# A change to a kernel

A Trainium2 kernel in Tile for eight cores. Each change is traced through the code before it is run; then its result is given, and at the end why.

## The inputs

From the reference program:

~~~python
kernel_name = 'mk_macaron_d2_jaxref_r8_7d0402'
~~~

The reference program's inputs, by name, type and shape, before any split over the cores:

~~~text
L0_attn_x: bfloat16 [8, 256, 128]
L0_attn_ln_scale: bfloat16 [128]
L0_attn_ln_bias: bfloat16 [128]
L0_attn_W_hidden: bfloat16 [128, 512]
L0_attn_b_hidden: bfloat16 [512]
L0_attn_W_qk: bfloat16 [128, 128]
L0_attn_b_qk: bfloat16 [128]
L0_attn_os_weight: bfloat16 [2, 128]
L0_attn_os_bias: bfloat16 [2, 128]
L0_attn_W_out: bfloat16 [256, 128]
L0_attn_b_out: bfloat16 [128]
L0_ffn_norm_scale: bfloat16 [128]
L0_ffn_w_router: bfloat16 [8, 128]
L0_ffn_w_up: bfloat16 [8, 512, 128]
L0_ffn_w_down: bfloat16 [8, 128, 256]
L1_attn_wq: bfloat16 [128, 64]
L1_attn_bq: bfloat16 [64]
L1_attn_wk: bfloat16 [128, 64]
L1_attn_bk: bfloat16 [64]
L1_attn_wv: bfloat16 [128, 128]
L1_attn_bv: bfloat16 [128]
L1_attn_wo: bfloat16 [128, 128]
L1_attn_bo: bfloat16 [128]
L1_ffn_norm_scale: bfloat16 [128]
L1_ffn_w_router: bfloat16 [8, 128]
L1_ffn_w_up: bfloat16 [8, 704, 128]
L1_ffn_w_down: bfloat16 [8, 128, 352]
~~~

## The kernel

This version passes the check below.

~~~python
import random
import concourse.bass as bass
from concourse import mybir
F32 = mybir.dt.float32
BF = mybir.dt.bfloat16
HF = mybir.dt.float16
ACT = mybir.ActivationFunctionType
ALU = mybir.AluOpType
ENG = mybir.EngineType
P = 128
E = 8
NA = 6
NB = E - NA
ALL = ("core_a", "core_b", "hbm")
class Tile:
    def __init__(self, pool, shape, dt, name, tag=None, bufs=None, real=None, psum=False):
        self.pool, self.shape, self.dt, self.name = pool, list(shape), dt, name
        self.tag, self.bufs, self.real, self.psum = tag, bufs, real, psum
        self.closed = None
        self.hist = []
        self.ops = []
    def __getitem__(self, idx):
        return View(self, [], self.shape, 0, self.shape[1])[idx]
class View:
    def __init__(self, tile, chain, shape, lo, hi):
        self.tile, self.chain, self.shape, self.lo, self.hi = tile, chain, list(shape), lo, hi
    def __getitem__(self, idx):
        it = idx if isinstance(idx, tuple) else (idx,)
        shape, lo, hi = [], self.lo, self.hi
        for d, n in enumerate(self.shape):
            i = it[d] if d < len(it) else slice(None)
            a, b = (i, i + 1) if isinstance(i, int) else i.indices(n)[:2]
            if not isinstance(i, int):
                shape.append(b - a)
            if d == 1 and not self.chain:
                lo, hi = a, b
        return View(self.tile, self.chain + [("get", idx, {})], shape, lo, hi)
    def rearrange(self, pat, **kw):
        lhs, rhs = (p.split() for p in pat.replace("(", " ( ").replace(")", " ) ").split("->"))
        def groups(tok):
            out, cur = [], None
            for x in tok:
                if x == "(":
                    cur = []
                elif x == ")":
                    out.append(cur)
                    cur = None
                elif cur is None:
                    out.append([x])
                else:
                    cur.append(x)
            return out
        size = dict(kw)
        for names, n in zip(groups(lhs), self.shape):
            known = 1
            for x in names:
                known *= size.get(x, 1)
            for x in names:
                if x not in size:
                    size[x] = n // known
        shape = []
        for names in groups(rhs):
            n = 1
            for x in names:
                n *= size[x]
            shape.append(n)
        return View(self.tile, self.chain + [("rearrange", pat, kw)], shape, self.lo, self.hi)
    def unsqueeze(self, d):
        shape = self.shape[:d] + [1] + self.shape[d:]
        return View(self.tile, self.chain + [("unsqueeze", d, {})], shape, self.lo, self.hi)
    def broadcast_to(self, shape):
        return View(self.tile, self.chain + [("broadcast_to", shape, {})], shape, self.lo, self.hi)
    def size(self):
        n = 1
        for x in self.shape[1:]:
            n *= x
        return n
    def ap(self):
        t = self.tile
        if t.real is None:
            kw = {} if t.tag is None else {"tag": t.tag}
            if t.bufs is not None:
                kw["bufs"] = t.bufs
            t.real = t.pool.tile(t.shape, t.dt, name=t.name, **kw)
        v = t.real
        for what, arg, kw in self.chain:
            v = v[arg] if what == "get" else getattr(v, what)(arg, **kw)
        return v if self.chain else v[:]
class Op:
    __slots__ = ("eng", "emit", "cost", "preds", "succs", "prio", "idx", "start", "end", "news", "tiles", "npred", "est", "est0", "bias", "preads", "key")
LAT = {
    ("PE", "ACT"): 197, ("PE", "DVE"): 196, ("PE", "PE"): 0, ("PE", "POOL"): 196,
    ("ACT", "PE"): 175, ("ACT", "DVE"): 150, ("ACT", "ACT"): 170, ("ACT", "POOL"): 150,
    ("DVE", "PE"): 172, ("DVE", "ACT"): 200, ("DVE", "DVE"): 125, ("DVE", "POOL"): 155,
    ("POOL", "PE"): 110, ("POOL", "DVE"): 75, ("POOL", "ACT"): 110, ("POOL", "POOL"): 98,
}
LOOK = 60
NOISE, SEED = 200, 124976
AHEAD = 4000
ENGINES = ("PE", "ACT", "DVE", "POOL")
FIFO_SLOTS = {"gu": 4, "p0": 1, "p1": 1, "px0": 1, "px1": 1, "s": 6, "h": 6}
class Recorder:
    def __init__(self, nc):
        self.nc = nc
        self.sync = nc.sync
        self.bias = 0
        self.after = None
        self.ops = []
        self.vector = Proxy(self, "DVE", nc.vector)
        self.scalar = Proxy(self, "ACT", nc.scalar)
        self.tensor = Proxy(self, "PE", nc.tensor)
        self.gpsimd = Proxy(self, "POOL", nc.gpsimd)
    def load(self, queue, out, src, ready):
        queue.dma_start(out=out.ap(), in_=src)
        op = Op()
        op.eng, op.emit, op.cost, op.est = "DMA", None, 0, ready
        self.add(op, [], [out])
    def add(self, op, reads, writes):
        op.idx, op.bias, op.est0 = len(self.ops), self.bias, op.est
        op.preads = [v.tile for v in reads if v.tile.psum]
        op.preds, op.succs, op.news = {}, [], []
        op.tiles = []
        for v, w in [(v, False) for v in reads] + [(v, True) for v in writes]:
            t = v.tile
            for lo, hi, p, pw in t.hist:
                if p is not op and lo < v.hi and v.lo < hi and (w or pw):
                    raw = pw and not w
                    op.preds[p] = max(op.preds.get(p, 0), 1 if raw else 0)
        for v, w in [(v, False) for v in reads] + [(v, True) for v in writes]:
            v.tile.hist.append((v.lo, v.hi, op, w))
            if not v.tile.ops or v.tile.ops[-1] is not op:
                v.tile.ops.append(op)
            op.tiles.append(v.tile)
        if self.after is not None:
            op.preds.setdefault(self.after, 0)
        self.ops.append(op)
        return op
    def special(self, eng, emit, cost, reads, writes):
        op = Op()
        op.eng, op.emit, op.cost, op.est = eng, emit, cost, 0
        return self.add(op, reads, writes)
    def schedule(self, look, ahead, noise, seed):
        ops = self.ops
        for op in ops:
            op.npred, op.succs, op.est = len(op.preds), [], op.est0
            op.start = op.end = None
            for t in op.tiles:
                t.readers = {}
            for p in op.preds:
                p.succs.append(op)
        def lat(p, q):
            if p.eng == q.eng and not q.preds.get(p):
                return 0
            return LAT.get((p.eng, q.eng), 0)
        for op in reversed(ops):
            op.prio = op.cost + max((s.prio + lat(op, s) for s in op.succs), default=0)
        rng = random.Random(seed)
        for op in ops:
            op.key = op.prio + ahead * op.bias + noise * rng.random()
        slots = {k: [] for k in FIFO_SLOTS}
        placed = set()
        queue = {k: [] for k in FIFO_SLOTS if k != "gu" and k not in "sh"}
        seen = set()
        for op in ops:
            for t in op.tiles:
                if t.tag in queue and id(t) not in seen:
                    seen.add(id(t))
                    queue[t.tag].append(t)
        free = {e: 0.0 for e in ENGINES}
        ready = {e: [] for e in ENGINES}
        order = []
        def release(op):
            for s in op.succs:
                s.npred -= 1
                if s.npred == 0:
                    enter(s)
        def enter(op):
            if op.eng == "DMA":
                op.start = op.end = max([op.est] + [p.end + op.cost for p in op.preds])
                release(op)
                return
            op.est = max([op.est] + [p.end + lat(p, op) for p in op.preds])
            ready[op.eng].append(op)
        for op in [op for op in ops if op.npred == 0]:
            enter(op)
        def earliest(op):
            t0 = max(op.est, free[op.eng])
            for t in op.preads:
                for e, o in t.readers.items():
                    if e != op.eng:
                        t0 = max(t0, o.end + LAT[e, op.eng])
            for t in op.tiles:
                if t.tag in slots and id(t) not in placed:
                    if t.tag in queue and queue[t.tag][0] is not t:
                        return None
                    held = slots[t.tag]
                    if len(held) >= FIFO_SLOTS[t.tag]:
                        old = held[-FIFO_SLOTS[t.tag]]
                        for o in old.ops:
                            if o.end is None:
                                return None
                            t0 = max(t0, o.end + lat(o, op))
            return t0
        left = sum(op.eng != "DMA" for op in ops)
        while left:
            best = None
            for e in ENGINES:
                cand = [(earliest(op), op) for op in ready[e]]
                cand = [c for c in cand if c[0] is not None]
                if not cand:
                    continue
                first = min(c[0] for c in cand)
                t0, op = max((c for c in cand if c[0] <= first + look), key=lambda c: c[1].key)
                if best is None or t0 < best[0]:
                    best = (t0, op)
            assert best is not None, "no operation can go"
            t0, op = best
            ready[op.eng].remove(op)
            op.start, op.end = t0, t0 + op.cost * (1.6 if op.eng == "PE" and t0 < 4500 else 1)
            free_before = free[op.eng]
            free[op.eng] = op.end
            for t in op.tiles:
                if t.tag in slots and id(t) not in placed:
                    placed.add(id(t))
                    slots[t.tag].append(t)
                    if t.tag in queue:
                        queue[t.tag].pop(0)
            for t in op.preads:
                t.readers[op.eng] = op
            if op.eng == "PE":
                gap = t0 - free_before
                if t0 > 5000 and gap > 200 and all(o.end is not None and o.end <= free_before for t in slots["gu"][-4:] for o in t.ops):
                    order.append(int((gap - 60) / 68))
            order.append(op)
            release(op)
            left -= 1
        return order
def cost_of(eng, method, out, reads, kw):
    n = out.size()
    aps = sum(isinstance(kw.get(k), View) for k in ("scalar", "scalar1", "scalar2", "scale", "bias"))
    wide = any(v.tile.dt == F32 for v in reads + [out])
    psum = any(v.tile.psum for v in reads)
    if eng == "PE":
        f32 = any(v.tile.dt == F32 and not v.tile.psum for v in reads)
        return max(n * 0.52 * (2 if f32 and method == "transpose" else 4 if f32 else 1), 14)
    if eng == "ACT":
        return 52 + n * 0.833 + 93 * aps + (42 if not psum else 0)
    if eng == "DVE":
        if method == "memset":
            return 10 + n
        if method == "reciprocal":
            return 62 + n * 6.35
        if method == "bn_stats":
            return 202
        fast = not psum and (not wide or method in ("tensor_copy", "tensor_scalar"))
        if method == "tensor_copy" and not wide:
            fast = True
        return 65 + n * 1.042 * (0.5 if fast else 1) + 61 * aps
    if method == "memset":
        return 135
    if method == "affine_select":
        return 123 + n * 0.89
    if method == "tensor_copy":
        return 171 + n * 0.74
    if kw.get("op") is not None and kw.get("op") == ALU.pow:
        return 505
    if n <= 8:
        return 150 + 80 * (aps > 0)
    return 130 + n * 2.25
class Proxy:
    def __init__(self, rec, eng, real):
        self.rec, self.eng, self.real = rec, eng, real
    def __getattr__(self, method):
        def call(*args, **kw):
            if args:
                kw = dict(kw, out=args[0])
                if method == "transpose":
                    kw["in_"], kw["identity"] = args[1], args[2]
            if method == "memset":
                kw["value"] = args[1]
            writes = [kw[k] for k in ("out", "accum_out") if isinstance(kw.get(k), View)]
            reads = [v for k, v in kw.items() if isinstance(v, View) and k not in ("out", "accum_out")]
            op = Op()
            op.eng, op.est = self.eng, 0
            op.cost = cost_of(self.eng, method, kw["out"], reads, kw)
            def emit():
                real = {k: v.ap() if isinstance(v, View) else v for k, v in kw.items()}
                fn = getattr(self.real, method)
                if method == "memset":
                    return fn(real["out"], real["value"])
                if method == "transpose":
                    return fn(real["out"], real["in_"], real["identity"])
                if method == "matmul":
                    return fn(real.pop("out"), **real)
                return fn(**real)
            op.emit = emit
            self.rec.add(op, reads, writes)
            if self.eng == "PE":
                t = kw["out"].tile
                if kw.get("start", True) and t.closed is not None:
                    op.preds.setdefault(t.closed, 0)
                if kw.get("stop", True):
                    t.closed = op
        return call
class Pool:
    def __init__(self, pool, psum=False, now=False):
        self.pool, self.psum, self.now = pool, psum, now
    def tile(self, shape, dt, name, tag=None, bufs=None):
        t = Tile(self.pool, shape, dt, name, tag, bufs, psum=self.psum)
        if self.now:
            t.real = self.pool.tile(shape, dt, name=name)
        return t
def input_shard_spec():
    return {
        "L0_attn_x": (ALL, None, None),
        "L1_ffn_w_up": (ALL, None, None),
        "L1_ffn_w_down": (ALL, None, None),
    }
def kernel(tc, ins, outs):
    nc0 = tc.nc
    nc = Recorder(nc0)
    out = outs[0]
    with (
        tc.sbuf_pool(name="const", bufs=1) as cp0,
        tc.sbuf_pool(name="stat", bufs=3) as sp0,
        tc.sbuf_pool(name="work", bufs=2) as wp0,
        tc.psum_pool(name="psum", bufs=1) as pp0,
    ):
        cp, sp, wp, pp = Pool(cp0, now=True), Pool(sp0), Pool(wp0), Pool(pp0, psum=True)
        def chain(t, shape, dt, name):
            return pp.tile(shape, dt, name=name, tag=f"p{t}", bufs=1)
        def wide(t, shape, dt, name):
            return pp.tile(shape, dt, name=name, tag=f"px{t}", bufs=1)
        def bulk(shape, dt, name):
            return pp.tile(shape, dt, name=name, tag="gu", bufs=4)
        row1 = lambda k: ins[k].rearrange("(a d) -> a d", a=1)
        junk = cp.tile([P, 1], F32, name="junk")
        nc.vector.memset(junk[:], 1.0)
        nc.scalar.activation(out=junk[:], in_=junk[:], func=ACT.Silu)
        def load(out, src, ready, q=nc0.sync):
            nc.load(q, out, src, ready)
        xb = cp.tile([P, 2, P], BF, name="xb")
        load(xb[:], ins["L0_attn_x"][0].rearrange("(t p) d -> p t d", p=P), 2350)
        rows = [cp.tile([9, P], BF, name=f"rows{l}") for l in range(2)]
        load(rows[0][0:8], ins["L0_ffn_w_router"][:, :], 2700, nc0.scalar)
        load(rows[0][8:9], row1("L0_ffn_norm_scale"), 3500, nc0.scalar)
        up0 = [cp.tile([P, 2, 2, 2, P], BF, name=f"up0_{j}") for j in range(4)]
        dn0 = [cp.tile([P, 2, 256], BF, name=f"dn0_{j}") for j in range(4)]
        for j in range(4):
            es = slice(2 * j, 2 * j + 2)
            load(
                up0[j][:].rearrange("p e k c d -> p (e k) (c d)"),
                ins["L0_ffn_w_up"][es].rearrange("e (k p c) d -> p (e k) (c d)", p=P, c=2),
                3440 + 1190 * j,
            )
            load(dn0[j][:], ins["L0_ffn_w_down"][es].rearrange("e d h -> d e h"), 3840 + 1190 * j)
        wh = cp.tile([P, 512], BF, name="wh")
        load(wh[:], ins["L0_attn_W_hidden"][:, :], 7810)
        wqk = cp.tile([P, P], BF, name="wqk")
        load(wqk[:], ins["L0_attn_W_qk"][:, :], 8000)
        rowb = cp.tile([7, P], BF, name="rowb")
        col = {}
        r = 0
        for key, ap, n in (
            ("lns", row1("L0_attn_ln_scale"), 1),
            ("lnb", row1("L0_attn_ln_bias"), 1),
            ("bqk", row1("L0_attn_b_qk"), 1),
            ("osw", ins["L0_attn_os_weight"][:, :], 2),
            ("osb", ins["L0_attn_os_bias"][:, :], 2),
        ):
            load(rowb[r : r + n, :], ap, 9000)
            col[key] = r
            r += n
        brow = cp.tile([1, 1024], BF, name="brow")
        load(brow[:, 0:512], row1("L0_attn_b_hidden"), 9330)
        up1 = cp.tile([88, 2, 4, P], BF, name="up1")
        load(
            up1[:].rearrange("p k c d -> p k (c d)"),
            ins["L1_ffn_w_up"][0].rearrange("(k p c) d -> p k (c d)", k=2, c=4),
            10250,
        )
        dn1 = cp.tile([P, 352], BF, name="dn1")
        load(dn1[:], ins["L1_ffn_w_down"][0], 10520)
        wout = cp.tile([P, 2, P], BF, name="wout")
        load(wout[:], ins["L0_attn_W_out"].rearrange("(c p) d -> p c d", p=P), 10880)
        load(brow[:, 512:640], row1("L0_attn_b_out"), 10880)
        load(rows[1][0:8], ins["L1_ffn_w_router"][:, :], 11250)
        load(rows[1][8:9], row1("L1_ffn_norm_scale"), 11620)
        wqkvb = cp.tile([P, 256], BF, name="wqkvb")
        wqkv = cp.tile([P, 256], HF, name="wqkv")
        load(wqkvb[:, 0:64], ins["L1_attn_wq"][:, :], 12090)
        load(wqkvb[:, 64:128], ins["L1_attn_wk"][:, :], 12460)
        load(wqkvb[:, 128:256], ins["L1_attn_wv"][:, :], 12930)
        wob = cp.tile([P, P], BF, name="wob")
        wo = cp.tile([P, P], HF, name="wo")
        load(wob[:], ins["L1_attn_wo"][:, :], 13310)
        load(brow[:, 640:704], row1("L1_attn_bq"), 13510)
        load(brow[:, 704:768], row1("L1_attn_bk"), 13890)
        load(brow[:, 768:896], row1("L1_attn_bv"), 14270)
        load(brow[:, 896:1024], row1("L1_attn_bo"), 14650)
        ones = cp.tile([P, P], F32, name="ones")
        nc.vector.memset(ones[:], 1.0)
        idf = cp.tile([P, P], F32, name="idf")
        nc.gpsimd.affine_select(out=idf[:], in_=ones[:], pattern=[[1, P]], compare_op=ALU.is_equal, fill=0.0, base=0, channel_multiplier=-1)
        idb = cp.tile([P, P], BF, name="idb")
        nc.vector.tensor_copy(out=idb[:], in_=idf[:])
        idh = cp.tile([P, P], HF, name="idh")
        nc.vector.tensor_copy(out=idh[:], in_=idf[:])
        mhalf = cp.tile([P, 1], F32, name="mhalf")
        nc.vector.memset(mhalf[:], -0.5)
        invd = cp.tile([P, P], F32, name="invd")
        nc.gpsimd.memset(invd[:], 1.0 / P)
        FF = (1.0 + 1e-6) ** -0.5
        FA = (1.0 + 1e-5) ** -0.5
        nsc = [cp.tile([P, 1], F32, name=f"nsc{l}") for l in range(2)]
        wc = [cp.tile([P, 8], F32, name=f"wc{l}") for l in range(2)]
        wrm = cp.tile([P, P], BF, name="wrm")
        nc.vector.memset(wrm[:], 1.0)
        def keep_warm(n, src=None):
            src = wrm[:] if src is None else src
            w = bulk([P, P], F32, "warm")
            for _ in range(n):
                nc.tensor.matmul(w[:], lhsT=src, rhs=src, start=True, stop=True)
        def router_consts(l):
            vp = bulk([P, 9], BF, "vp")
            nc.tensor.transpose(vp[:], rows[l][:, :], idb[0:9, 0:9])
            nc.vector.tensor_scalar(out=nsc[l][:], in0=vp[:, 8:9], scalar1=FF, scalar2=None, op0=ALU.mult)
            w = cp.tile([P, 8], F32, name=f"wsc{l}")
            nc.vector.tensor_scalar(out=w[:], in0=vp[:, 0:8], scalar1=nsc[l][:], scalar2=0.5 if l else 1.0, op0=ALU.mult, op1=ALU.mult)
            yield
            mp = bulk([P, 8], F32, "mp")
            nc.tensor.matmul(mp[:], lhsT=invd[:], rhs=w[:], start=True, stop=True)
            nc.vector.scalar_tensor_tensor(out=wc[l][:], in0=mp[:], scalar=-1.0, in1=w[:], op0=ALU.mult, op1=ALU.add)
        X = [None, None]
        upT0 = [cp.tile([P, 2, 2, P], HF, name=f"upT0_{e}") for e in range(E)]
        dnT0 = [cp.tile([P, 2, 2, P], HF, name=f"dnT0_{j}") for j in range(E // 2)]
        def prep_up(e, new):
            ps = new([P, 4, P], BF, "tps")
            for k in range(2):
                for c in range(2):
                    nc.tensor.transpose(ps[:, 2 * k + c], up0[e // 2][:, e % 2, k, c], idb[:])
            nc.vector.tensor_copy(out=upT0[e][:].rearrange("p a b c -> p (a b c)"), in_=ps[:].rearrange("p a b -> p (a b)"))
        def prep_dn(j, new):
            ps = new([P, 4, P], BF, "tpd")
            for i in range(2):
                dv = dn0[j][:, i].rearrange("d (p c) -> d c p", c=2)
                for c in range(2):
                    nc.tensor.transpose(ps[:, 2 * i + c], dv[:, c], idb[:])
            nc.scalar.copy(out=dnT0[j][:].rearrange("p a b c -> p (a b c)"), in_=ps[:].rearrange("p a b -> p (a b)"))
        gathered = cp.tile([P, 1], F32, name="gathered")
        mine1 = cp.tile([P, 9, P], HF, name="mine1")
        every1 = cp.tile([P, E, 9, P], HF, name="every1")
        def prep1():
            nc.gpsimd.memset(mine1[96:128, 8], 0.0)
            nc.gpsimd.memset(mine1[:, 2, 96:128], 0.0)
            nc.gpsimd.memset(mine1[:, 5, 96:128], 0.0)
            dp = cp.tile([P, 352], BF, name="dp")
            nc.gpsimd.tensor_copy(out=dp[:].rearrange("d (c p) -> d c p", c=4), in_=dn1[:].rearrange("d (p c) -> d c p", c=4))
            for k in range(2):
                ps = bulk([P, 4, 88], BF, "tps")
                for c in range(4):
                    nc.tensor.transpose(ps[:, c], up1[:, k, c], idb[0:88, 0:88])
                nc.vector.tensor_copy(
                    out=mine1[:, 3 * k : 3 * k + 3].rearrange("p a b -> p (a b)")[:, 0:352],
                    in_=ps[:].rearrange("p a b -> p (a b)"),
                )
            ps2 = bulk([P, 3, P], BF, "tps2")
            for c in range(3):
                n = P if c < 2 else 96
                nc.tensor.transpose(ps2[0:n, c], dp[:, c * P : c * P + n], idb[:])
            nc.scalar.copy(out=mine1[:, 6:8], in_=ps2[:, 0:2])
            nc.scalar.copy(out=mine1[0:96, 8], in_=ps2[0:96, 2])
            def gather():
                with tc.collective(replica_groups=[list(range(8))], shared_outs=[every1.real[:]], sems=1) as cc:
                    (recv,) = cc.sems
                    cc.remote_dma_broadcast_einops(
                        every1.real[:].rearrange("p r a b -> p r (a b)"),
                        mine1.real[:].rearrange("p a b -> p (a b)"),
                        remote_sem=recv, repeat="R p f -> S p R f",
                    )
                    cc.wait_inc(recv, 16, acquire=[every1.real[:]])
            nc.special("POOL", gather, 100, [mine1[:]], [gathered[:]])
            op = Op()
            op.eng, op.emit, op.cost, op.est = "DMA", None, 9000, 0
            nc.add(op, [gathered[:]], [every1[:]])
        def moments(t):
            st = sp.tile([P, 6], F32, name=f"st{t}")
            nc.vector.bn_stats(out=st[:], in_=X[t][:])
            mv = sp.tile([P, 2], F32, name=f"mv{t}")
            nc.vector.bn_aggr(out=mv[:], in_=st[:])
            return mv
        def rpow(t, mv, eps, name, k=1.0):
            a = sp.tile([P, 1], F32, name=f"{name}a{t}")
            if k == 1.0:
                nc.vector.tensor_scalar(out=a[:], in0=mv[:, 1:2], scalar1=eps, scalar2=None, op0=ALU.add)
            else:
                nc.vector.tensor_scalar(out=a[:], in0=mv[:, 1:2], scalar1=eps, scalar2=k, op0=ALU.add, op1=ALU.mult)
            o = sp.tile([P, 1], F32, name=f"{name}{t}")
            nc.gpsimd.tensor_tensor(out=o[:], in0=a[:], in1=mhalf[:], op=ALU.pow)
            return o
        class Ffn:
            pass
        def normalized(t, mv, r, dt, name):
            xn = wp.tile([P, P], dt, name=f"{name}{t}")
            nc.vector.tensor_scalar(out=xn[:], in0=X[t][:], scalar1=mv[:, 0:1], scalar2=r[:], op0=ALU.subtract, op1=ALU.mult)
            return xn
        dg_ins = {}
        def diag(t, c, e0, n, name):
            dg = wp.tile([P, n, P], HF, name=f"{name}{t}", bufs=2)
            nc.gpsimd.affine_select(
                out=dg[:], in_=c[:, e0 : e0 + n].unsqueeze(2).broadcast_to([P, n, P]),
                pattern=[[0, n], [1, P]], compare_op=ALU.is_equal, fill=0.0, base=0, channel_multiplier=-1,
            )
            return dg
        def ffn_pre(l, t, f):
            mv = moments(t)
            rq = rpow(t, mv, 1e-11 / (1 + 1e-6), "rq")
            f.cb = chain(t, [P, 4, P], F32, "cb")
            nc.tensor.transpose(f.cb[:, 3], X[t][:], idf[:])
            yield
            x32 = wp.tile([P, P], F32, name=f"x32{t}")
            nc.scalar.copy(out=x32[:], in_=f.cb[:, 3])
            yield
            xh = normalized(t, mv, rq, HF, "xh")
            yield
            nc.tensor.matmul(f.cb[:, 0], lhsT=xh[:], rhs=idh[:], start=True, stop=True)
            sc = f.cb[:, 1, 0:8]
            nc.tensor.matmul(sc, lhsT=x32[:], rhs=wc[l][:], start=True, stop=True)
            yield
            xT = wp.tile([P, P], HF, name=f"xT{t}")
            nc.scalar.activation(out=xT[:], in_=f.cb[:, 0], func=ACT.Identity, scale=nsc[l][:])
            f.xT = xT[:]
            mx = sp.tile([P, 8], F32, name=f"mx{t}")
            nc.vector.max(out=mx[:], in_=sc)
            ss = sp.tile([P, 8], F32, name=f"ss{t}")
            nc.vector.tensor_copy(out=ss[:], in_=sc)
            nb = sp.tile([P, 1], F32, name=f"nb{t}")
            th = sp.tile([P, 8], F32, name=f"th{t}")
            mk = sp.tile([P, 8], F32, name=f"mk{t}")
            c = sp.tile([P, 8], F32, name=f"c{t}")
            if l == 0:
                nc.vector.tensor_tensor(out=nb[:], in0=mx[:, 0:1], in1=mx[:, 1:2], op=ALU.add)
                nc.vector.scalar_tensor_tensor(out=nb[:], in0=nb[:], scalar=-0.5, in1=rq[:], op0=ALU.mult, op1=ALU.mult)
                yield
                nc.scalar.activation(out=th[:], in_=ss[:], func=ACT.Tanh, scale=rq[:], bias=nb[:])
                yield
                nc.vector.tensor_scalar(out=mk[:], in0=ss[:], scalar1=mx[:, 1:2], scalar2=0.25, op0=ALU.is_ge, op1=ALU.mult)
                nc.vector.scalar_tensor_tensor(out=c[:], in0=th[:], scalar=1.0, in1=mk[:], op0=ALU.add, op1=ALU.mult)
            else:
                nc.vector.scalar_tensor_tensor(out=nb[:], in0=mx[:, 0:1], scalar=-1.0, in1=rq[:], op0=ALU.mult, op1=ALU.mult)
                yield
                nc.scalar.activation(out=th[:], in_=ss[:], func=ACT.Tanh, scale=rq[:], bias=nb[:])
                yield
                nc.vector.tensor_scalar(out=mk[:], in0=ss[:], scalar1=mx[:, 1:2], scalar2=0.5, op0=ALU.is_ge, op1=ALU.mult)
                de = sp.tile([P, 8], F32, name=f"de{t}")
                nc.vector.tensor_scalar(out=de[:], in0=th[:], scalar1=-1.0, scalar2=1.0, op0=ALU.mult, op1=ALU.add)
                nc.vector.reciprocal(out=de[:], in_=de[:])
                ex = sp.tile([P, 8], F32, name=f"ex{t}")
                z = sp.tile([P, 1], F32, name=f"z{t}")
                nc.vector.scalar_tensor_tensor(out=ex[:], in0=th[:], scalar=1.0, in1=de[:], op0=ALU.add, op1=ALU.mult, accum_out=z[:])
                nc.vector.reciprocal(out=z[:], in_=z[:])
                nc.vector.scalar_tensor_tensor(out=c[:], in0=ex[:], scalar=z[:], in1=mk[:], op0=ALU.mult, op1=ALU.mult)
            dg = diag(t, c, NA, NB, "dgb")
            f.dg = diag(t, c, 0, NA, "dga")
            yield
            xp = f.cb[:, 1:3]
            nc.tensor.matmul(xp, lhsT=xh[:], rhs=dg[:], start=True, stop=True)
            yield
            f.xs = wp.tile([P, NB, P], HF, name=f"xs{t}", bufs=2)
            nc.scalar.activation(out=f.xs[:], in_=xp, func=ACT.Identity, scale=nsc[l][:])
            rh = sp.tile([P, 1], F32, name=f"rh{t}")
            nc.gpsimd.tensor_scalar(out=rh[:], in0=mv[:, 1:2], scalar1=1e-5, scalar2=4.0, op0=ALU.add, op1=ALU.mult)
            nc.gpsimd.tensor_tensor(out=rh[:], in0=rh[:], in1=mhalf[:], op=ALU.pow)
            nm = sp.tile([P, 1], F32, name=f"nm{t}")
            nc.gpsimd.tensor_scalar(out=nm[:], in0=mv[:, 0:1], scalar1=rh[:], scalar2=-1.0, op0=ALU.mult, op1=ALU.mult)
            r1 = sp.tile([P, 1], F32, name=f"r1{t}")
            nc.gpsimd.tensor_scalar(out=r1[:], in0=rh[:], scalar1=1.0, scalar2=1.0, op0=ALU.mult, op1=ALU.add)
            f.base = wp.tile([P, P], F32, name=f"base{t}")
            nc.gpsimd.tensor_scalar(out=f.base[:], in0=X[t][:], scalar1=r1[:], scalar2=nm[:], op0=ALU.mult, op1=ALU.add)
            yield
        def weights(l, e, kind, c):
            if l == 0:
                return (upT0[e][:, 0, c], upT0[e][:, 1, c], dnT0[e // 2][:, e % 2, c])[kind]
            return every1[:, e, 3 * kind + c]
        def ffn_bulk(l, t, f, out=None):
            nch = 2 if l == 0 else 3
            wide_ya = wide(t, [P, 4, P], F32, "ya")
            ya = [wide_ya[:, e] for e in range(4)] + [f.cb[:, 0], f.cb[:, 1]]
            y = f.cb[:, 3]
            yas = wp.tile([P, NA, P], HF, name=f"yas{t}", bufs=2)
            ngr = nch * E // 4
            hs = {}
            f.turn = None
            us = {}
            def mm(gr):
                ch = [divmod(4 * gr + i, nch) for i in range(4)]
                g = bulk([P, 4, P], F32, "g")
                u = bulk([P, 4, P], F32, "u")
                nc.after = f.turn
                for i, (e, c) in enumerate(ch):
                    nc.tensor.matmul(g[:, i], lhsT=weights(l, e, 1, c), rhs=f.xT, start=True, stop=True)
                nc.after = nc.ops[-1]
                for i, (e, c) in enumerate(ch):
                    nc.tensor.matmul(u[:, i], lhsT=weights(l, e, 0, c), rhs=f.xT if e < NA else f.xs[:, e - NA], start=True, stop=True)
                nc.after, f.turn = None, nc.ops[-1]
                s = wp.tile([P, 4, P], HF, name="s", tag="s", bufs=6)
                nc.scalar.activation(out=s[:], in_=g[:], func=ACT.Silu)
                us[gr] = u, s
            def mul(gr):
                u, s = us.pop(gr)
                h = wp.tile([P, 4, P], HF, name="h", tag="h", bufs=6)
                nc.vector.tensor_tensor(out=h[:], in0=u[:], in1=s[:], op=ALU.mult)
                hs[gr] = h
            def down(gr):
                h = hs.pop(gr)
                if gr == ngr - 1:
                    for e in range(NA):
                        nc.tensor.matmul(y, lhsT=f.dg[:, e], rhs=yas[:, e], start=(l == 0 and e == 0), stop=False)
                for i in range(4):
                    e, c = divmod(4 * gr + i, nch)
                    k = 96 if c == 2 else P
                    w = weights(l, e, 2, c)[0:k]
                    if e < NA:
                        nc.tensor.matmul(ya[e], lhsT=h[0:k, i], rhs=w, start=(c == 0), stop=(c == nch - 1))
                    else:
                        nc.tensor.matmul(y, lhsT=h[0:k, i], rhs=w, start=(l == 1 and e == NA and c == 0), stop=(e == E - 1 and c == nch - 1))
                    if (e, c) == (3, nch - 1):
                        nc.scalar.copy(out=yas[:, 0:4], in_=wide_ya[:])
                    if (e, c) == (NA - 1, nch - 1):
                        nc.scalar.copy(out=yas[:, 4:6], in_=f.cb[:, 0:2])
            mm(0)
            yield
            mul(0)
            yield
            for gr in range(ngr - 1):
                mm(gr + 1)
                yield
                down(gr)
                yield
                mul(gr + 1)
                yield
            down(ngr - 1)
            if out is None:
                X[t] = wp.tile([P, P], F32, name=f"X{t}", tag=f"X{t}")
                out = X[t][:]
            nc.vector.tensor_tensor(out=out, in0=y, in1=f.base[:], op=ALU.add)
        def run(it):
            for _ in it:
                pass
        def lnT(t, eps, dt, f, scale=None, bias=None):
            mv = moments(t)
            r = rpow(t, mv, eps, "ra")
            yield
            xn = normalized(t, mv, r, dt, "xnb")
            yield
            f.cb = chain(t, [P, 4, P], F32, "cbb")
            nc.tensor.matmul(f.cb[:, 0], lhsT=xn[:], rhs=(idb if dt == BF else idh)[:], start=True, stop=True)
            yield
            xT = wp.tile([P, P], dt, name=f"xTb{t}")
            if scale is not None:
                nc.scalar.activation(out=xT[:], in_=f.cb[:, 0], func=ACT.Identity, scale=scale, bias=bias)
            else:
                nc.scalar.copy(out=xT[:], in_=f.cb[:, 0])
            f.xT = xT
            yield
        a0 = {}
        def attn0_pre(t, f):
            yield from lnT(t, 1e-10 / (1 + 1e-5), BF, f, lnsf[:], C("lnb"))
            xT = f.xT
            qk = f.cb[:, 1]
            nc.tensor.matmul(qk, lhsT=wqk[:], rhs=xT[:], start=True, stop=True)
            vg = wide(t, [P, 4, P], F32, "vg")
            nc.tensor.matmul(vg[:, 0:2], lhsT=oneb[0:1, :], rhs=brow[:, 0:256], start=True, stop=False)
            nc.tensor.matmul(vg[:, 0:2], lhsT=xT[:], rhs=wh[:, 0:256], start=False, stop=True)
            for c in range(2):
                nc.tensor.matmul(vg[:, 2 + c], lhsT=brow[:, 256 + c * P : 384 + c * P], rhs=oneb[0:1, :], start=True, stop=False)
                nc.tensor.matmul(vg[:, 2 + c], lhsT=wh[:, 256 + c * P : 384 + c * P], rhs=xT[:], start=False, stop=True)
            yield
            qks = wp.tile([P, P], F32, name=f"qks{t}")
            nc.scalar.activation(out=qks[:], in_=qk, func=ACT.Silu, bias=C("bqk"))
            yield
            nc.vector.tensor_scalar(out=a0["k"][:, t], in0=qks[:], scalar1=C("osw", 1), scalar2=C("osb", 1), op0=ALU.mult, op1=ALU.add)
            nc.vector.tensor_scalar(out=a0["q"][:, t], in0=qks[:], scalar1=osn[:, 0:1], scalar2=osn[:, 1:2], op0=ALU.mult, op1=ALU.add)
            v = wp.tile([P, 4, P], BF, name=f"vgs{t}")
            nc.scalar.activation(out=v[:], in_=vg[:], func=ACT.Silu)
            a0["vg", t] = v
            yield
        def attn0_post(t, f):
            sm = f.cb[:, 2:4]
            for j in range(2):
                nc.tensor.matmul(sm[:, j], lhsT=a0["k"][:, j], rhs=a0["q"][:, t], start=True, stop=True)
            yield
            rl = wp.tile([P, 2, P], BF, name=f"rl{t}")
            nc.scalar.activation(out=rl[:], in_=sm, func=ACT.Relu)
            yield
            at = wp.tile([P, 2, P], BF, name=f"at{t}")
            nc.vector.tensor_tensor(out=at[:], in0=rl[:], in1=rl[:], op=ALU.mult)
            yield
            y = f.cb[:, 0]
            nc.tensor.matmul(y, lhsT=oneb[0:1, :], rhs=brow[:, 512:640], start=True, stop=False)
            op = wide(t, [P, 2, P], F32, "op")
            for c in range(2):
                for j in range(2):
                    nc.tensor.matmul(op[:, c], lhsT=a0["vg", j][:, c], rhs=at[:, j], start=(j == 0), stop=(j == 1))
            yield
            o = wp.tile([P, 2, P], BF, name=f"o{t}")
            nc.vector.tensor_tensor(out=o[:], in0=op[:], in1=a0["vg", t][:, 2:4], op=ALU.mult)
            yield
            for c in range(2):
                nc.tensor.matmul(y, lhsT=o[:, c], rhs=wout[:, c], start=False, stop=(c == 1))
            yield
            a = wp.tile([P, P], F32, name=f"X{t}", tag=f"X{t}")
            nc.vector.tensor_tensor(out=a[:], in0=y, in1=X[t][:], op=ALU.add)
            X[t] = a
        prods = {}
        def attn1(t):
            f = Ffn()
            yield from lnT(t, 1e-5, HF, f)
            qp = wide(t, [P, 256], F32, "qp")
            nc.tensor.matmul(qp[:], lhsT=oneb[0:1, :], rhs=brow[:, 640:896], start=True, stop=False)
            nc.tensor.matmul(qp[:], lhsT=f.xT[:], rhs=wqkv[:], start=False, stop=True)
            yield
            mn = wp.tile([P, P], F32, name=f"mn{t}")
            nc.vector.tensor_scalar(out=mn[:], in0=qp[:, 0:P], scalar1=-1.0, scalar2=1e-30, op0=ALU.mult, op1=ALU.max)
            rl = wp.tile([P, P], F32, name=f"rlq{t}")
            nc.scalar.activation(out=rl[:], in_=qp[:, 0:P], func=ACT.Relu)
            yield
            de = wp.tile([P, P], F32, name=f"den{t}")
            nc.scalar.activation(out=de[:], in_=mn[:], func=ACT.Silu)
            si = wp.tile([P, P], F32, name=f"si{t}")
            nc.scalar.activation(out=si[:], in_=mn[:], func=ACT.Silu, scale=-1.0)
            v = wp.tile([P, P], F32, name=f"vv{t}")
            nc.scalar.copy(out=v[:], in_=qp[:, P:256])
            ph = wp.tile([P, P], F32, name=f"phi{t}")
            def phi(lo, hi):
                d, p = de[:, lo:hi], ph[:, lo:hi]
                nc.vector.reciprocal(out=d, in_=d)
                nc.vector.scalar_tensor_tensor(out=p, in0=si[:, lo:hi], scalar=-1.0, in1=d, op0=ALU.mult, op1=ALU.mult)
                nc.vector.tensor_tensor(out=p, in0=p, in1=rl[:, lo:hi], op=ALU.add)
            yield
            phi(64, 128)
            yield
            pr = wp.tile([P, 576], HF, name=f"prod{t}")
            kk = ph[:, 64:128].rearrange("p (h f) -> p f h", f=4)
            qq = ph[:, 0:64].rearrange("p (h f) -> p f h", f=4)
            for q in range(4):
                (nc.gpsimd if q == 0 else nc.vector).tensor_tensor(
                    out=pr[:, q * P : q * P + P].rearrange("p (h g) -> p h g", g=8),
                    in0=kk[:, q].unsqueeze(2).broadcast_to([P, 16, 8]),
                    in1=v[:].rearrange("p (h g) -> p h g", g=8),
                    op=ALU.mult,
                )
            nc.gpsimd.tensor_copy(out=pr[:, 512:576].rearrange("p (f h) -> p f h", f=4), in_=kk)
            yield
            phi(0, 64)
            prods[t] = pr
            yield
            ks = f.cb[:, 1, 0:64]
            kv = wide(t, [P, 512], F32, "kv")
            for s in range(t + 1):
                m = tri if s == t else oneh
                nc.tensor.matmul(ks, lhsT=m[:], rhs=prods[s][:, 512:576], start=(s == 0), stop=(s == t))
                nc.tensor.matmul(kv[:], lhsT=m[:], rhs=prods[s][:, 0:512], start=(s == 0), stop=(s == t))
            yield
            qk = wp.tile([P, 64], F32, name=f"qkp{t}")
            nc.vector.tensor_tensor(out=qk[:].rearrange("p (f h) -> p f h", f=4), in0=ks.rearrange("p (f h) -> p f h", f=4), in1=qq, op=ALU.mult)
            z = sp.tile([P, 16], F32, name=f"zz{t}")
            nc.vector.tensor_reduce(out=z[:], in_=qk[:].rearrange("p (f h) -> p h f", f=4), axis=mybir.AxisListType.X, op=ALU.add)
            nc.vector.tensor_scalar(out=z[:], in0=z[:], scalar1=1e-6, scalar2=None, op0=ALU.add)
            nc.vector.reciprocal(out=z[:], in_=z[:])
            qz = wp.tile([P, 4, 16], F32, name=f"qz{t}")
            nc.vector.tensor_tensor(out=qz[:], in0=qq, in1=z[:].unsqueeze(1).broadcast_to([P, 4, 16]), op=ALU.mult)
            w = wp.tile([P, 4, P], HF, name=f"num{t}")
            nc.vector.tensor_tensor(
                out=w[:].rearrange("p f (h g) -> p (f h) g", g=8),
                in0=kv[:].rearrange("p (f g) -> p f g", g=8),
                in1=qz[:].rearrange("p f h -> p (f h)").unsqueeze(2).broadcast_to([P, 64, 8]),
                op=ALU.mult,
            )
            yield
            tp = f.cb[:, 2]
            for i in range(4):
                nc.tensor.matmul(tp, lhsT=w[:, i], rhs=idh[:], start=(i == 0), stop=(i == 3))
            yield
            oT = wp.tile([P, P], HF, name=f"oT{t}")
            nc.scalar.copy(out=oT[:], in_=tp)
            yield
            y = f.cb[:, 3]
            nc.tensor.matmul(y, lhsT=oneb[0:1, :], rhs=brow[:, 896:1024], start=True, stop=False)
            nc.tensor.matmul(y, lhsT=oT[:], rhs=wo[:], start=False, stop=True)
            yield
            a = wp.tile([P, P], F32, name=f"X{t}", tag=f"X{t}")
            nc.vector.tensor_tensor(out=a[:], in0=y, in1=X[t][:], op=ALU.add)
            X[t] = a
        fA, fB = Ffn(), Ffn()
        pA, pB = ffn_pre(0, 0, fA), ffn_pre(0, 1, fB)
        rc = router_consts(0)
        b = ffn_bulk(0, 0, fA)
        def wconv():
            nc.scalar.copy(out=wqkv[:], in_=wqkvb[:])
            nc.scalar.copy(out=wo[:], in_=wob[:])
        def late_consts():
            vpb = bulk([P, 7], BF, "vpb")
            nc.tensor.transpose(vpb[:], rowb[:, :], idb[0:7, 0:7])
            nc.vector.tensor_copy(out=vecb[:], in_=vpb[:])
            nc.vector.tensor_scalar(out=lnsf[:], in0=C("lns"), scalar1=FA, scalar2=None, op0=ALU.mult)
            for i, k in enumerate(("osw", "osb")):
                nc.vector.tensor_scalar(out=osn[:, i : i + 1], in0=C(k), scalar1=1.0 / 256, scalar2=None, op0=ALU.mult)
        tri = cp.tile([P, P], HF, name="tri")
        nc.gpsimd.affine_select(out=tri[:], in_=ones[:], pattern=[[1, P]], compare_op=ALU.is_ge, fill=0.0, base=0, channel_multiplier=-1)
        oneb = cp.tile([P, P], BF, name="oneb")
        nc.gpsimd.memset(oneb[:], 1.0)
        oneh = cp.tile([P, P], HF, name="oneh")
        nc.gpsimd.memset(oneh[:], 1.0)
        vecb = cp.tile([P, 7], F32, name="vecb")
        C = lambda k, i=0: vecb[:, col[k] + i : col[k] + i + 1]
        lnsf = cp.tile([P, 1], F32, name="lnsf")
        osn = cp.tile([P, 2], F32, name="osn")
        a0["q"] = cp.tile([P, 2, P], BF, name="qT")
        a0["k"] = cp.tile([P, 2, P], BF, name="kT")
        keep_warm(28)
        for t in range(2):
            X[t] = wp.tile([P, P], F32, name=f"X{t}", tag=f"X{t}")
            nc.vector.tensor_copy(out=X[t][:], in_=xb[:, t])
        w0, w1 = (lambda *a: wide(0, *a)), (lambda *a: wide(1, *a))
        run(rc)
        prep_up(0, w0)
        prep_up(1, w1)
        prep_dn(0, w0)
        prep_up(2, bulk)
        prep_up(3, w1)
        prep_up(4, w1)
        prep_up(5, bulk)
        prep_dn(1, w1)
        prep_up(6, bulk)
        prep_up(7, w1)
        prep_dn(2, w1)
        prep_dn(3, w1)
        nc.bias = 1
        run(pA)
        run(b)
        nc.bias = 0
        run(pB)
        run(ffn_bulk(0, 1, fB))
        late_consts()
        run(router_consts(1))
        wconv()
        prep1()
        aA, aB = Ffn(), Ffn()
        nc.bias = 1
        run(attn0_pre(0, aA))
        nc.bias = 0
        run(attn0_pre(1, aB))
        run(attn0_post(0, aA))
        run(attn0_post(1, aB))
        def ffn(l, t, out=None):
            f = Ffn()
            nc.bias = int(t == 0)
            run(ffn_pre(l, t, f))
            run(ffn_bulk(l, t, f, out))
            nc.bias = 0
        mine = [cp.tile([P, P], BF, name=f"mine{t}") for t in range(2)]
        for l in range(2):
            for t in range(2):
                ffn(l, t)
        for t in range(2):
            nc.bias = int(t == 0)
            run(attn1(t))
        for t in range(2):
            ffn(1, t, mine[t][:])
        every = [cp.tile([P, 8, P], BF, name=f"every{t}") for t in range(2)]
        def send(t):
            def go():
                with tc.collective(replica_groups=[list(range(8))], shared_outs=[every[t].real[:]], sems=1) as cc:
                    (recv,) = cc.sems
                    cc.remote_dma_broadcast_einops(every[t].real[:], mine[t].real[:], remote_sem=recv, repeat="R p f -> S p R f")
                    cc.wait_inc(recv, 16, acquire=[every[t].real[:]])
                nc0.sync.dma_start(out=out[:, t * P : (t + 1) * P].rearrange("r p d -> p r d"), in_=every[t].real[:])
            nc.special("POOL", go, 100, [mine[t][:]], [every[t][:]])
        send(0)
        send(1)
        order = nc.schedule(LOOK, AHEAD, NOISE, SEED)
        with tc.manual_schedule(engines={ENG.PE, ENG.Activation, ENG.DVE, ENG.Pool}):
            for op in order:
                if isinstance(op, int):
                    w = pp0.tile([P, P], F32, name="warm", tag="gu", bufs=4)
                    for _ in range(op):
                        nc0.tensor.matmul(w[:], lhsT=wrm.real[:], rhs=wrm.real[:], start=True, stop=True)
                else:
                    op.emit()
~~~

## The check

Each version is built for the chip and then run in the instruction-level simulator with its race detector on. The run must end, and the outputs must be finite and agree with the reference within bounds. A version can fail by a data race, a semaphore race, a deadlock, NaN or inf, wrong values, a read of memory that it has not written, or a refusal by the build. The simulator fills memory that was never written with NaN and refuses most reads of bytes that still belong to an earlier tile. Tile gives a tile its slot at its first write; tiles of one tag take their slots in the order in which the code first writes them, while other ready work may be reordered; a deadlock over slots is found when the kernel is built.

## Change 1, to the kernel above

~~~diff
--- before.py
+++ after.py
@@ -869,12 +869,17 @@
         for t in range(2):
             ffn(1, t, mine[t][:])
         every = [cp.tile([P, 8, P], BF, name=f"every{t}") for t in range(2)]
+        final = {}
         def send(t):
             def go():
-                with tc.collective(replica_groups=[list(range(8))], shared_outs=[every[t].real[:]], sems=1) as cc:
-                    (recv,) = cc.sems
-                    cc.remote_dma_broadcast_einops(every[t].real[:], mine[t].real[:], remote_sem=recv, repeat="R p f -> S p R f")
-                    cc.wait_inc(recv, 16, acquire=[every[t].real[:]])
+                if t == 0:
+                    final["cm"] = tc.collective(replica_groups=[list(range(8))], shared_outs=[e.real[:] for e in every], sems=2)
+                    final["cc"] = final["cm"].__enter__()
+                cc = final["cc"]
+                cc.remote_dma_broadcast_einops(every[t].real[:], mine[t].real[:], remote_sem=cc.sems[t], repeat="R p f -> S p R f")
+                cc.wait_inc(cc.sems[t], 16, acquire=[every[t].real[:]])
+                if t == 1:
+                    final["cm"].__exit__(None, None, None)
                 nc0.sync.dma_start(out=out[:, t * P : (t + 1) * P].rearrange("r p d -> p r d"), in_=every[t].real[:])
             nc.special("POOL", go, 100, [mine[t][:]], [every[t][:]])
         send(0)
~~~

### Trace

1. The diff, hunk by hunk.
 - `final = {}`: a Python dictionary shared by the two `send` closures. It touches no memory.
 - The `with tc.collective(..., sems=1)` block inside `go` is removed. There was one per `t`, each with `shared_outs=[every[t].real[:]]`.
 - For `t == 0`, one collective is entered with both `every` buffers as `shared_outs` and `sems=2`. The context and its manager go into `final`.
 - Both calls broadcast `mine[t]` into `every[t]` with `cc.sems[t]`, then `wait_inc(cc.sems[t], 16, acquire=[every[t].real[:]])`.
 - For `t == 1` the context is exited after the second wait.
 - The store to `out` keeps its text. For `t == 0` it now lies inside the open context.

2. Who calls `go`, and when? `nc.special("POOL", go, 100, [mine[t][:]], [every[t][:]])` only records an operation. `go` runs from `op.emit()` in the final loop, inside `tc.manual_schedule`. `__enter__` therefore runs when send(0) is emitted and `__exit__` when send(1) is emitted, with whatever the scheduler put between them.

3. Could send(1) be emitted first, so that `final["cc"]` is missing? No edge joins the two: send(0) reads mine[0] and writes every[0], while send(1) reads mine[1] and writes every[1]. The order comes from the simulated times. All t = 0 blocks of the last ffn are recorded under `nc.bias = int(t == 0)`, and the key adds `ahead * op.bias`, with `AHEAD = 4000`, against noise of at most 200. attn1(0) also runs with bias 1, and attn1(1) needs `prods[0]`. Tile 0 thus leads tile 1, so mine[0] ends first and send(0) enters the POOL ready list first. Both sends have bias 0, but send(1) is not ready at that point. The dictionary is filled before it is read. The exact times are not printed, yet the bias makes the opposite order implausible.

4. The names captured: `t` is the argument of `send`, so each closure has its own 0 or 1. `every` is a list of two tiles complete before either `send` call. Both come from `cp`, which is created with `now=True`, so `.real` exists. `mine[t].real` exists for the same reason. The list comprehension gives two `[128, 8, 128]` bf16 views. Capacity does not change.

5. Semaphore values. Before, each collective had one semaphore and one wait for 16 after one broadcast from each of eight cores. Now `cc.sems[0]` receives only broadcasts of `mine[0]`, and `cc.sems[1]` only those of `mine[1]`. Each core issues one of each, so each semaphore sees the same increments as before and each wait still asks for 16. Could arrivals for tile 1 satisfy the wait for tile 0? A fast core may send tile 1 while a slow core still waits for tile 0, but those increments go to the other semaphore. The Trainium skill's DMA page warns of two transfers in flight sharing one semaphore; separate indices avoid that.

6. Is a peer's `every[1]` ready when another core writes it? Both buffers are listed in `shared_outs` at entry, so the opening handshake covers both. Nothing in the kernel writes or reads either buffer before: each is named only in `send`. A remote write to every[1] cannot meet an older local access.

7. Is `mine[1]` written before its broadcast? At entry mine[1] may still be unwritten. The last writer is `nc.vector.tensor_tensor(out=out, in0=y, in1=f.base[:], op=ALU.add)`, emitted before send(1), which has it as a predecessor. The broadcast of mine[1] is emitted in send(1), after that write, so the access history contains the write. The broadcast names `mine[t].real[:]` as its source, as before. Entry names only the `every` buffers, so it takes nothing from mine[1].

8. The store for tile 0 now precedes the exit. Does it still wait for arrival? It reads `every[0].real[:]` on `nc0.sync`, while the wait is on Pool. The wait line carries `acquire=[every[t].real[:]]`, which ties that instruction to those bytes, and the store follows it in emitted order. A dependency from the acquiring wait to the store can form per instruction, without the exit. If the context held its contents as one atomic section, that tracking could be lost; the body of `tc.collective` is not printed, so this stays unknown.

9. What else lies inside the open context? Between the emits come tile 1's last matmuls, Silu activations, multiplications and copies on PE, ACT and DVE, and perhaps warm matmuls. They touch `gu`, `px1`, `p1`, `s`, `h` and mine[1], none of them in `shared_outs`. Their dependencies are among themselves and precede send(1).

10. Can it hang? On Pool the order is entry, broadcast 0, wait 0, any remaining Pool work for tile 1, broadcast 1, wait 1, exit. Wait 0 needs the peers' first broadcasts, which need only mine[0] and the entry signals. No core needs anything of tile 1 to send tile 0. Wait 1 needs each peer to pass its wait 0, which does not depend on tile 1. All cores run the same order, so no cycle forms. Pool blocked in wait 0 delays later Pool work for tile 1, as the former separate wait did.

11. The end: the exit follows wait 1 on Pool. The last store reads every[1] after the acquire and after the exit. The two stores cover `0:128` and `128:256` of the second dimension of `out`, which are disjoint. No new operand reaches PSUM and no new dtype appears.

12. Weighing. The riskiest new access is the store of every[0] inside the open collective, closed by `acquire=[every[t].real[:]]` on the preceding wait. The remaining doubt is whether the builder allows a collective to stay open across other engines' instructions and that store; a refusal or a lost dependency would follow if not. The printed lines show no fault, so the forecast is that the version passes, with moderate confidence.

Verdict before the run: it passes the check (chance of passing: 62 in 100).

### Result

The version deadlocked.

~~~text
concourse.bass_interp.DeadlockException: Deadlock detected!
Tile every1_202 (needed by I-1916, InstRemoteDMABroadcastHostgenTriggerAnt from kernel.py::877) is waiting for a slot of tag 'every1' (without tag= or offset=, a tile's tag is its name) of pool 'const' (bufs=1); all of that tag's slots are held by every1_187.
If the tiles on a line above must be live at the same time, raise bufs= for their tag or give some of them another tag.
Core 0, ins I-1917, InstRegisterAlu from kernel.py::877 deadlocked waiting for instruction I-1916, InstRemoteDMABroadcastHostgenTriggerAnt from kernel.py::877 to start in instruction I-1917
Core 0, ins I-1918, InstRemoteDMABroadcastHostgenTriggerAnt from kernel.py::879 deadlocked waiting for instruction I-1916, InstRemoteDMABroadcastHostgenTriggerAnt from kernel.py::877 to complete in instruction I-1918
Core 0, ins I-1918, InstRemoteDMABroadcastHostgenTriggerAnt from kernel.py::879 deadlocked waiting for instruction I-1917, InstRegisterAlu from kernel.py::877 to start in instruction I-1918
Core 0, ins I-1919, InstRemoteWaitInc from kernel.py::880 deadlocked waiting for instruction I-1918, InstRemoteDMABroadcastHostgenTriggerAnt from kernel.py::879 to complete in instruction I-1919
Core 0, ins I-1919, InstRemoteWaitInc from kernel.py::880 deadlocked waiting for instruction I-1916, InstRemoteDMABroadcastHostgenTriggerAnt from kernel.py::877 to start in instruction I-1919
Core 0, ins I-1920, InstDMACopy from kernel.py::883 deadlocked waiting for instruction I-1919, InstRemoteWaitInc from kernel.py::880 to complete in instruction I-1920
Core 0, ins I-1925, InstTensorScalarAffineSelect from kernel.py::295 deadlocked waiting for instruction I-1919, InstRemoteWaitInc from kernel.py::880 to start in instruction I-1925
Core 0, ins I-1936, InstTensorScalarAffineSelect from kernel.py::295 deadlocked waiting for instruction I-1925, InstTensorScalarAffineSelect from kernel.py::295 to start in instruction I-1936
[cut]
~~~

## Trying a fix

Entry on line 877 needs `every1_202`, but `every1_187` holds the only slot of tag `every1` in `const`. Two tiles carry that name: the gathered weights, `name="every1"`, and the final `every[1]`, from `name=f"every{t}"`. The change's `shared_outs=[e.real[:] for e in every]` moves the first use of `every[1]` up to send(0). Tile 1's last `ffn` still reads the weights through `weights(1, ...)`, and Pool work such as I-1925, likely its diagonals, stands behind entry. Thus entry waits for the release and the readers wait for entry. The message is cut after I-1936. The repair can give `every[1]` its own slot. Another name keeps the single entry and `bufs=1`. `mine1` and `mine[1]` share a tag likewise, so they are separated too.

~~~diff
--- before.py
+++ after.py
@@ -860,5 +860,5 @@
             run(ffn_bulk(l, t, f, out))
             nc.bias = 0
-        mine = [cp.tile([P, P], BF, name=f"mine{t}") for t in range(2)]
+        mine = [cp.tile([P, P], BF, name=f"result{t}") for t in range(2)]
         for l in range(2):
             for t in range(2):
@@ -869,5 +869,5 @@
         for t in range(2):
             ffn(1, t, mine[t][:])
-        every = [cp.tile([P, 8, P], BF, name=f"every{t}") for t in range(2)]
+        every = [cp.tile([P, 8, P], BF, name=f"final{t}") for t in range(2)]
         final = {}
         def send(t):
~~~

Entry no longer asks for bytes of the gathered weights, so the remaining readers can follow it. The two separate slots add 2048 and 256 bytes per partition, small beside about 208 KiB. No other printed tile is named `final` or `result`. The hidden risk is the collective left open over other Pool work and the first store; each broadcast still has its own semaphore, and each store its own acquire. Passing is therefore likely. Chance of passing: 86 in 100.

The patched version passed the check.

The run confirms that both renames together remove the deadlock in the check; it was not run on a chip. The patch cures the fault for the check and keeps the early entry, for 2048 + 256 bytes per partition. The rename of `mine` was not tested alone, so the run does not prove it necessary. A `tag=` on either `every1` tile would not be enough alone: with `now=True` the wrapper calls `self.pool.tile(shape, dt, name=name)` and drops the tag. That I-1925 is one of the "diagonals" is inferred, and the lines that would tie the weight readers to it are cut from the message.

## Why change 1 failed

The deciding rule is in the message: without `tag=` or `offset=`, "a tile's tag is its name". Tiles of one tag with `bufs=1` take turns on one slot. The second asks for it at its first write, for which the entry that lists it in `shared_outs` counts here, and gets it once the first is released.

Before the change, that first use of `every[1]` came in send(1). It came after mine[1] had been written, hence after tile 1's `ffn(1, 1)` had read the weights for the last time. The shared name did no harm only because of that order.

On a chip. The build stops while the instructions are being ordered, so no program exists and nothing reaches a chip.

The trace in hindsight. Step 6 went wrong: "Nothing in the kernel writes or reads either buffer before: each is named only in `send`." It checked the Python variables and not the names given to the pool. Step 4 has the same gap: it saw that both tiles have `.real`, though a slot comes only at first write, and the change moves that write.

Step 9 listed the work left for tile 1 but omitted its weight reads from `every1` and the Pool selects. So its "Their dependencies are among themselves" is false: the release that entry needs waits for those reads. Step 10 mentioned remaining Pool work, yet sought cycles only between cores. Its "No core needs anything of tile 1 to send tile 0" is false, since broadcast 0 stands behind that entry, and so is its "no cycle forms". Its "Pool blocked in wait 0" is also false: `cc.wait_inc` by default executes nothing and holds no engine; this core's later accesses to the acquired buffer wait. So "Wait 1 needs each peer to pass its wait 0" is false too, and I-1925 waits for I-1919 to start only because of its place in Pool's order.

The 16 in step 5 is right: eight senders add 2 each. Step 12's doubt about a collective left open is answered by the patched version, which keeps it open. Its "The printed lines show no fault" is false, since both names are printed, and the riskiest new access was the entry's use of `every[1]`, not the store of `every[0]`.

To carry over. When a change moves a tile's first use earlier, as by listing it in an earlier collective's `shared_outs`, expand every formatted tile name and look for another tile with the same tag in that pool. If one exists, and the tag has too few slots for both, check that the last uses of the earlier tile do not wait for the moved instruction, whether by queue order or by data.
